# A change to a kernel

A Trainium2 kernel in raw Bass. Each change is traced through the code before it is run; then its result is given, and at the end why.

## The inputs

From the reference program:

~~~python
kernel_name = 'mk_perceiver_d2_seqx_r8_b15bf7'
~~~

The reference program's inputs, by name, type and shape:

~~~text
x: float32 [1, 64, 128]
ctx_1024: float32 [1, 6272, 128]
L0_xattn_Wq: float32 [128, 128]
L0_xattn_bq: float32 [128]
L0_xattn_Wk: float32 [128, 128]
L0_xattn_bk: float32 [128]
L0_xattn_Wv: float32 [128, 128]
L0_xattn_bv: float32 [128]
L0_xattn_Wo: float32 [128, 128]
L0_xattn_bo: float32 [128]
L0_attn_Wq: float32 [16, 64, 128]
L0_attn_bq: float32 [16, 64]
L0_attn_Wk: float32 [16, 64, 128]
L0_attn_bk: float32 [16, 64]
L0_attn_Wv: float32 [16, 64, 128]
L0_attn_bv: float32 [16, 64]
L0_attn_proj: float32 [1024, 128]
L0_ffn_router_w: float32 [128, 8]
L0_ffn_w1: float32 [8, 128, 128]
L0_ffn_w2: float32 [8, 128, 128]
L0_ffn_shared_gate_up: float32 [128, 256]
L0_ffn_shared_down: float32 [128, 128]
L0_ffn_shared_gate_w: float32 [128, 1]
L1_xattn_Wq: float32 [128, 128]
L1_xattn_bq: float32 [128]
L1_xattn_Wk: float32 [128, 128]
L1_xattn_bk: float32 [128]
L1_xattn_Wv: float32 [128, 128]
L1_xattn_bv: float32 [128]
L1_xattn_Wp: float32 [128, 128]
L1_xattn_bp: float32 [128]
L1_xattn_q_gamma: float32 [8]
L1_xattn_q_beta: float32 [8]
L1_xattn_k_gamma: float32 [8]
L1_xattn_k_beta: float32 [8]
L1_attn_qkv_w: float32 [384, 128]
L1_attn_qkv_b: float32 [384]
L1_attn_proj_w: float32 [128, 128]
L1_attn_proj_b: float32 [128]
L1_ffn_gate_w: float32 [128, 32]
L1_ffn_shared_gate_w: float32 [128, 256]
L1_ffn_shared_up_w: float32 [128, 256]
L1_ffn_shared_down_w: float32 [256, 128]
L1_ffn_routed_gate_w: float32 [32, 128, 256]
L1_ffn_routed_up_w: float32 [32, 128, 256]
L1_ffn_routed_down_w: float32 [32, 256, 128]
~~~

## The kernel

This version passes the check below. Parts that the changes do not touch are left out, as marked.

~~~python
from contextlib import ExitStack
import numpy as np
import concourse.bass as bass
from concourse import mybir
F32 = mybir.dt.float32
F32R = mybir.dt.float32r
U32 = mybir.dt.uint32
ALU = mybir.AluOpType
ACT = mybir.ActivationFunctionType
AX = mybir.AxisListType.X
P = 128
T = 64
D = 128
S = 6272
H = 16
DH = D // H
NG = 4
HG = H // NG
GC = HG * DH
GQ = HG * T
NT = S // P
BT = 4
NB = -(-NT // BT)
CW = BT * P
AUG = DH + 1
# ... lines 26 to 28 left out
E0, E1 = 8, 32
# ... lines 30 to 55 left out
SLOTS = slot_list()
EARLY_SLOTS = 2
def slots_of_steps():
    out, at = [], EARLY_SLOTS
# ... lines 60 to 69 left out
READS_OF_LAYER = NB + uses(SLOTS)
def bank(s, p=0):
# ... lines 72 to 74 left out
def reads_before(l, s):
    return l * READS_OF_LAYER + NB + uses(SLOTS[:s])
# ... lines 77 to 83 left out
DONE = {"out": 4, "ln1": 6, "qk": 10, "v": 14, "probs": 16, "z": 16, "ln2": 18, "ffn": 24, "h": STEPS, "ln3": STEPS}
# ... lines 85 to 88 left out
    at = c + KEYS_AHEAD
# ... lines 90 to 101 left out
HE_CHUNKS = [(0, 2), (2, 8), (8, 16), (16, 24), (24, E1)]
# ... lines 103 to 107 left out
CONST = [("ident", P, P), ("avg", P, P), ("sel", P, 2 * AUG), ("fold", P, T), ("hmask", QROWS, HG),
         ("headmask", P, H), ("causal", P, T), ("iota", P, E1), ("cos", T, DH), ("sin", T, DH),
         ("qgb", QROWS, 2), ("kgb", P, 2), ("x", T, D)]
ROWS = [("bv0", T, D), ("bo0", T, D), ("bv1", T, D), ("bp1", T, D), ("bproj1", T, D), ("bqkv1", T, 3 * D)]
SMALL1 = [("wv1", P, D), ("wp1", P, D), ("wproj1", P, D), ("gate1", P, E1)]
RAW1 = [("wk1", P, D), ("wq1", P, D), ("cen", P, P), ("cen3", P, NG * QROWS), ("bk1", P, 1), ("bq1x3", QROWS, NG)]
TAIL1 = [("wqkv1", P, 3 * D), ("sgu1", P, 2 * F1), ("sdown1", P, 2 * D)]
# ... lines 115 to 118 left out
assert (E1 - NEAR) * EW <= words("first") + words("early") + words("late")
def perceiver(nc, ctxT, packs, experts, out):
    with ExitStack() as ctx:
        def sb(name, shape, dt=F32):
            return ctx.enter_context(nc.sbuf_tensor(name, shape, dt))
        def sem(name):
            return ctx.enter_context(nc.semaphore(name))
        ps = ctx.enter_context(nc.psum_tensor("ps", [P, 8, 512], F32))
        arena = sb("arena", [P, 3 * S])
        ctx_sb, khi, klo = arena[:, 0:S], arena[:, S:2 * S], arena[:, 2 * S:3 * S]
        kst = sb("kst", [P, 2, S], F32R)
        qst = sb("qst", [P, NG, GQ], F32R)
        vaug = sb("vaug", [P, NT, H, AUG])
        prob = sb("prob", [P, PROBS, BT * GQ])
        w0 = sb("w0", [P, words("first") + words("early") + words("late")])
        consts = sb("consts", [P, words("const")])
        rows = sb("rows", [T, words("rows")])
        small1 = sb("small1", [P, words("small1")])
        wk1c = sb("wk1c", [P, D])
        wq1c = sb("wq1c", [P, D])
        qgb1 = sb("qgb1", [P, 2])
        spread = sb("spread", [P, P])
        qsel = sb("qsel", [P, COPIES + 1])
        bk1c = sb("bk1c", [P, 1])
        bk1g = sb("bk1g", [P, 1])
        bq1c = sb("bq1c", [P, 1])
        y = sb("y", [T, D])
        yT2 = sb("yT2", [P, 2 * T])
        attT = sb("attT", [P, T])
        avsb = sb("avsb", [P, GQ])
        eps_col = sb("eps_col", [P, 1])
        mx = sb("mx", [P, 2, NB])
        mtop = sb("mtop", [P, 2])
        mhl = sb("mhl", [P, 2, GC])
        st6 = sb("st6", [T, 6])
        mv = sb("mv", [T, 2])
        lnv = sb("lnv", [T, 1])
# ... lines 156 to 161 stand in the diff
                "small1": (small1, 0), "raw1": (w0, late_at),
                "tail1": (arena, NEAR * EW)}
        for pack, items in PACKS.items():
            t, at = base[pack]
            for name, r, w in items:
                view[name] = t[0:r, at:at + w]
                at += w
        ident = view["ident"]
        yT = yT2[:, 0:T]
        x = view["x"]
        flat = prob.rearrange("p a b -> p (a b)")
        scratch = flat[:, 2048:3072]
# ... lines 174 to 180 stand in the diff
        vflat = vaug.rearrange("p t h a -> p (t h a)")
        f1_mask, f1_x, f1_h1 = (vflat[:, k * E1 * T:(k + 1) * E1 * T].rearrange("p (e q) -> p e q", e=E1) for k in range(3))
        f1_he = (f1_x, f1_h1)
        f1_u, f1_sig, f1_h = (flat[0:T, k * 2 * F1:(k + 1) * 2 * F1].rearrange("p (w f) -> p w f", w=2) for k in range(3))
        f1_hT, y2, f1_row = flat[:, 1536:1792], flat[:, 1792:1920], flat[:, 1920:1984]
        def expert(e):
# ... lines 187 to 204 left out
        max_read = sem("max_read")
# ... lines 206 to 223 left out
        def ev(name):
            if name not in once:
                once[name] = sem(name)
            return once[name]
        block = ctx.enter_context(nc.Block())
        @block.sync
        def _(sp):
# ... lines 231 to 234 left out
            def stack(l, g, k):
# ... lines 236 to 243 left out
                for c, low in enumerate(KEY_COPIES):
                    sp.dma_start(kst[c:P:COPIES, G % 2, a:b].bitcast(F32),
                                 (klo if low else khi)[g * GC:(g + 1) * GC, a:b]).then_inc(in_stack[G % 2][k], 16)
# ... lines 247 to 291 left out
        def _(pool):
# ... lines 293 to 297 left out
            nc.gpsimd.memset(vaug[:, :, :, DH], 1.0).then_inc(v_ones, 1)
# ... lines 299 to 309 left out
            for c in range(NB):
                a, b = c * CW, c * CW + width(c)
                pool.wait_ge(k_rstd, c + 1)
                nc.gpsimd.tensor_tensor(klo[:, a:b], klo[:, a:b], khi[:, a:b], ALU.mult).then_inc(k_scaled, 1)
        @block.scalar
        def _(act):
            n = [0]
            def link(ins):
                n[0] += 1
                ins.then_inc(act_step, 1)
                act.wait_ge(act_step, n[0])
            act.dma_start(consts[:, :], packs["const"]).then_inc(in_pack["const"], 16)
            nc.scalar.preload_act_table_set("natural_log_exp_and_others")
            def v_out(l, c):
                k = tiles(c)
                act.wait_ge(v_proj, l * NB + c + 1)
                nc.scalar.activation(vaug[:, BT * c:BT * c + k, :, 0:DH],
                                     ps[:, v_bank(l, c), 0:k * D].rearrange("p (t h d) -> p t h d", t=k, h=H),
                                     ACT.Copy).then_inc(v_set, 1)
# ... lines 329 to 334 left out
            def keys_until(n):
                for step in range(key_step[0], n):
                    c = step // 2
                    if step % 2 == 0 and c < NB:
                        a, b = c * CW, c * CW + width(c)
                        act.wait_ge(k_proj, NB + c + 1)
                        nc.scalar.activation(klo[:, a:b], ps[:, c % 2, 0:width(c)], ACT.Identity, bias=bk1g[:, 0:1],
                                             scale=view["kgb"][:, 0:1])
                        nc.scalar.activation(khi[:, a:b], ps[:, c % 2, 0:width(c)], ACT.Square,
                                             bias=bk1c[:, 0:1]).then_inc(k_sq, 1)
                    if step % 2 and c >= 1:
# ... lines 346 to 349 left out
                        nc.scalar.activation(khi[:, a:b], khi[:, a:b], ACT.Exp, scale=-0.5).then_inc(k_rstd, 1)
                    key_step[0] = step + 1
            def exps(l):
                for g in range(NG):
                    for i in range(NB):
# ... lines 355 to 360 left out
                        nc.scalar.activation(prob[:, B % PROBS, :].rearrange("p (u c) -> p u c", u=2)[:, :, 0:w],
                                             ps[:, b0:b0 + 2, 0:w], ACT.Exp, scale=XSCALE).then_inc(exp_done, 1)
# ... lines 363 to 365 left out
            def norm_std(tag):
                act.wait_ge(ln_var, nth(tag))
                link(nc.scalar.activation(lnv[:, 0:1], mv[:, 1:2], ACT.Ln, bias=eps_col[0:T, 0:1]))
                nc.scalar.activation(rstd[:, 0:1], lnv[:, 0:1], ACT.Exp, scale=-0.5).then_inc(ln_std, 1)
# ... lines 370 to 386 left out
            nc.scalar.activation(sa_s[:], sa_s[:], ACT.Exp, scale=SD ** -0.5).then_inc(ev("sa0_exp"), 1)
            keys_until(ACT_DONE["exp"])
            act.wait_ge(ev("sa0_v"), 1)
            nc.scalar.activation(sa_v[0:T, :], ps[0:T, 4:6, :].rearrange("p a b -> p (a b)"),
                                 ACT.Copy).then_inc(ev("sa0_vs"), 1)
# ... lines 392 to 396 left out
            nc.scalar.activation(stat[:, 0:E0], ps[:, 6, 0:E0], ACT.Exp, bias=stat[:, 8:9], accum_out=stat[:, 9:10])
            nc.scalar.activation(stat[:, 10:11], ps[:, 6, E0:E0 + 1], ACT.Tanh, scale=0.5).then_inc(ev("ffn0_exp"), 1)
            act.wait_ge(ev("ffn0_hidden"), 1)
            nc.scalar.activation(f0_sig[:], ps[:, 4:6, :].rearrange("p a b -> p (a b)")[:, 0:SL * F0],
                                 ACT.Tanh, scale=0.5).then_inc(ev("ffn0_sig"), 1)
# ... lines 402 to 407 left out
            nc.scalar.activation(q_n[:, 0:T], ps[:, 6, 0:T], ACT.Square, bias=bq1c[:, 0:1]).then_inc(ev("q1_sq"), 1)
            act.wait_ge(ev("q1_var"), 1)
            link(nc.scalar.activation(q_n[:, T:2 * T], ps[:, 6, T:2 * T], ACT.Ln, bias=eps_col[:, 0:1]))
            nc.scalar.activation(q_n[:, T:2 * T], q_n[:, T:2 * T], ACT.Exp, scale=-0.5).then_inc(ev("q1_std"), 1)
            for c in range(1, NB - LAST_V):
# ... lines 413 to 422 stand in the diff
            nc.scalar.activation(stat[0:T, 8:9], stat[0:T, 0:1], ACT.Tanh, scale=0.5).then_inc(ev("top1_tanh"), 1)
            act.wait_ge(ev("ffn1_shared"), 1)
            nc.scalar.activation(f1_sig[:, 1, :], ps[0:T, 5, 0:F1], ACT.Tanh, scale=0.5).then_inc(ev("shared_tanh"), 1)
            act.wait_ge(ev("top1_score"), 1)
            act.wait_ge(ev("ffn1_gu"), 1)
            nc.scalar.activation(f1_sig[:, 0, :], ps[0:T, 4, 0:F1], ACT.Tanh, scale=stat[0:T, 11:12]).then_inc(ev("ffn1_sig"), 1)
        @block.vector
        def _(dve):
            n = [0]
            def link(ins):
                n[0] += 1
                ins.then_inc(dve_step, 1)
                dve.wait_ge(dve_step, n[0])
            V = nc.vector
            def norm(tag, copies=1):
# ... lines 438 to 441 left out
                V.tensor_scalar(y[:, :], x, mv[:, 0:1], rstd[:, 0:1], ALU.subtract, ALU.mult).then_inc(ln_y, 1)
                dve.wait_ge(ln_ps, nth(tag))
                V.tensor_copy(yT2[:, 0:copies * T].rearrange("p (c t) -> p c t", t=T),
                              ps[:, 7, 0:T].unsqueeze(1).to_broadcast([P, copies, T])).then_inc(ln_yT, 1)
            def stack_queries(rows):
                V.tensor_copy(q_b.bitcast(F32R), rows)
                link(V.tensor_scalar(q_a, rows, qsel[:, 2:3], None, ALU.mult))
                for h in range(HG):
                    r = slice(h * GC, (h + 1) * GC)
                    last = V.scalar_tensor_tensor(qst[r, :, h * T:(h + 1) * T], q_b[r, :].rearrange("p (g q) -> p g q", g=NG),
                                                  qsel[r, COPIES:COPIES + 1], q_a[r, :].rearrange("p (g q) -> p g q", g=NG),
                                                  ALU.mult, ALU.add)
                last.then_inc(q_ready, 1)
            def max_pair(l, k):
                dve.wait_ge(max_made, l * MADE_OF_LAYER + k + 1)
                V.tensor_reduce(mx[:, :, k], ps[:, pair_bank(k):pair_bank(k) + 2, 0:width(k)], AX, ALU.max).then_inc(max_read, 1)
            def max_slot(l, s):
                kind, g, k = SLOTS[s]
                dve.wait_ge(max_made, made(l, s) + 1)
                if kind == "max":
                    for p in range(2):
                        V.reduce_max(mx[:, p, k:k + 1], ps[:, bank(s, p), 0:width(k)], AX).then_inc(max_read, 1)
# ... lines 464 to 466 left out
                for p in range(2):
                    r, c = slice(p * HALF, p * HALF + GC), slice(p * P, (p + 1) * P)
                    V.tensor_tensor(qst[r, g, c], qst[r, g, c].bitcast(F32), ps[r, bank(s), 0:P],
                                    ALU.subtract).then_inc(shift_ready, 1)
                dve.wait_ge(shift_ready, 2 * (NG * l + g + 1))
                dve.sem_inc(max_read, 1)
            def shift(reads):
                dve.wait_ge(max_read, reads)
                link(V.tensor_reduce(mtop[:, :], mx[:, :, :], AX, ALU.max))
                hi, lo = (mhl[:, :, r] for r in SHIFT_ROWS)
                link(V.tensor_copy(hi.bitcast(F32R), mtop[:, :]))
                V.tensor_tensor(lo.bitcast(F32R), mtop[:, :], hi, ALU.subtract).then_inc(shift_cols, 1)
            def copy_acc(G):
# ... lines 480 to 482 left out
                V.tensor_copy(avsb[:, :], ps[:, ACC, 0:GQ]).then_inc(acc_copied, 1)
            key_step = [0]
            def keys_until(n):
                for c in range(key_step[0], min(n, NB)):
                    a, b = c * CW, c * CW + width(c)
                    dve.wait_ge(k_scaled, c + 1)
                    V.tensor_scalar(khi[:, a:b].bitcast(F32R), klo[:, a:b], view["kgb"][:, 1:2], None,
                                    ALU.add).then_inc(k_full, 1)
                    dve.wait_ge(k_full, NB + c + 1)
                    V.scalar_tensor_tensor(klo[:, a:b], klo[:, a:b], view["kgb"][:, 1:2], khi[:, a:b],
                                           ALU.add, ALU.subtract).then_inc(k_split, 1)
                    key_step[0] = c + 1
            def split(c):
                a, b = c * CW, c * CW + width(c)
                dve.wait_ge(k_full, c + 1)
                V.scalar_tensor_tensor(klo[:, a:b], ps[:, c % 2, 0:width(c)], view["bk0"], khi[:, a:b],
                                       ALU.add, ALU.subtract).then_inc(k_split, 1)
            def cross(l):
# ... lines 501 to 505 left out
                shift(reads_before(l, 0))
                for s in range(EARLY_SLOTS):
                    max_slot(l, s)
                for n, (front, back) in enumerate(STEP_SLOTS):
                    g, j = divmod(n, len(STEPS_OF_GROUP))
                    for s in front + back:
# ... lines 512 to 517 stand in the diff
                        V.tensor_copy(bk1c[:, :], ps[:, 7, D:D + 1])
                        V.tensor_tensor(bk1g[:, :], ps[:, 7, D:D + 1], view["kgb"][:, 0:1], ALU.mult)
                        V.tensor_copy(bq1c[:, :], ps[:, 7, D + 1:D + 2])
                        V.tensor_copy(qgb1[0:QROWS, :], view["qgb"])
# ... lines 522 to 535 stand in the diff
                link(V.tensor_tensor(x, ps[0:T, 6, 128:256], x, ALU.add))
            def shifted_scores(tag):
                s3 = sa_s[:].rearrange("p (j k) -> p j k", k=T)
                scores3 = ps[:, 6, :].rearrange("p (j k) -> p j k", k=T)
                dve.wait_ge(ev(f"{tag}_scores"), 1)
                link(V.tensor_reduce(stat[:, 0:8], scores3, AX, ALU.max))
                V.tensor_tensor(s3, scores3, stat[:, 0:8].unsqueeze(2).to_broadcast([P, 8, T]),
                                ALU.subtract).then_inc(ev(f"{tag}_shifted"), 1)
            def turned(tag, half):
                dve.wait_ge(ev(f"{tag}_pT"), half + 1)
                V.tensor_copy(sa_pT[0:T, half * 512:(half + 1) * 512], ps[0:T, 4 + half, :]).then_inc(ev(f"{tag}_pTs"), 1)
            V.memset(eps_col[:, :], EPS).then_inc(ev("eps_set"), 1)
            V.memset(qst[:, :, :].bitcast(F32), 0.0)
            V.memset(mhl[:, :, :], 0.0)
            dve.wait_ge(in_pack["const"], 16)
            V.memset(q_d, 0.0)
            V.tensor_reduce(q_n[:, 0:GC], ident.rearrange("p (g j) -> p j g", g=NG), AX, ALU.max)
# ... lines 553 to 558 stand in the diff
            dve.wait_ge(in_pack["first"], 16)
            split(0)
            dve.wait_ge(in_pack["early"], 16)
            dve.wait_ge(ev("q0_ps"), 1)
            link(V.tensor_copy(q_n[:, T:T + 1], ps[:, 6, GQ + T:GQ + T + 1]))
            for g in range(NG):
                r = slice(g * GC, (g + 1) * GC)
                last = V.tensor_scalar(q_d[r, g * T:(g + 1) * T], ps[r, 6, GQ:GQ + T], q_n[r, T:T + 1], None, ALU.add)
            last.then_inc(ev("q0_n"), 1)
            dve.wait_ge(ev("q0_rows"), 1)
            stack_queries(ps[:, 6, 0:GQ])
            for c in range(1, KEYS_AHEAD):
# ... lines 571 to 577 stand in the diff
            q3 = sa_q[:].rearrange("p (j c) -> p j c", j=NP_)
            for hh in range(2):
                r = slice(64 * hh, 64 * hh + 64)
                V.tensor_tensor(q3[r, :, r], ps[r, 4, :].rearrange("p (j q) -> p j q", q=T),
                                view["bqa"][r].unsqueeze(2).to_broadcast([64, NP_, T]), ALU.add)
            V.tensor_tensor(sa_k[:].rearrange("p (j q) -> p j q", q=T), ps[:, 5, :].rearrange("p (j q) -> p j q", q=T),
                            view["bka"].unsqueeze(2).to_broadcast([P, NP_, T]), ALU.add).then_inc(ev("sa0_qk"), 1)
            keys_until(HI_DONE["scores"])
            shifted_scores("sa0")
            s3 = sa_s[:].rearrange("p (j k) -> p j k", k=T)
            dve.wait_ge(ev("sa0_exp"), 1)
            link(V.tensor_reduce(stat[:, 8:16], s3, AX, ALU.add))
            link(V.reciprocal(stat[:, 8:16], stat[:, 8:16]))
            V.tensor_tensor(s3, s3, stat[:, 8:16].unsqueeze(2).to_broadcast([P, 8, T]),
                            ALU.mult).then_inc(ev("sa0_probs"), 1)
            turned("sa0", 0)
            turned("sa0", 1)
            keys_until(HI_DONE["z"])
            dve.wait_ge(ev("sa0_z"), 1)
            V.tensor_tensor(sa_k[:].rearrange("p (h q) -> p h q", h=SH), ps[:, 6, :].rearrange("p (h q) -> p h q", h=SH),
                            view["bva"].unsqueeze(2).to_broadcast([P, SH, T // 2]), ALU.add).then_inc(ev("sa0_zT"), 1)
            dve.wait_ge(ev("sa0_proj"), 1)
            link(V.scalar_tensor_tensor(x, ps[0:T, 7, 0:D], SD ** -0.5, x, ALU.mult, ALU.add))
            norm("ln2", 2)
            dve.wait_ge(ev("ffn0_logits"), 1)
            lg = stat[:, 16:16 + E0]
            link(V.tensor_copy(lg, ps[:, 6, 0:E0]))
            link(V.max(stat[:, 24:32], lg))
            V.tensor_scalar(stat[:, 8:9], stat[:, 24:25], -1.0, None, ALU.mult).then_inc(ev("ffn0_negmax"), 1)
            link(V.max_index(idx8[:, :], stat[:, 24:32], lg))
            link(V.tensor_copy(stat[:, 32:34], idx8[:, 0:2]))
            link(V.tensor_scalar(stat[:, 40:48], view["iota"][:, 0:E0], stat[:, 32:33], None, ALU.is_equal))
            link(V.scalar_tensor_tensor(stat[:, 40:48], view["iota"][:, 0:E0], stat[:, 33:34], stat[:, 40:48],
                                        ALU.is_equal, ALU.add))
            dve.wait_ge(ev("ffn0_exp"), 1)
            link(V.reciprocal(stat[:, 9:10], stat[:, 9:10]))
            link(V.tensor_scalar(stat[:, 9:10], stat[:, 9:10], 0.5, None, ALU.mult))
            wt = stat[:, 56:56 + SL]
            V.scalar_tensor_tensor(wt[0:T, :], stat[0:T, 0:SL], stat[0:T, 9:10], stat[0:T, 40:40 + SL],
                                   ALU.mult, ALU.mult)
            V.scalar_tensor_tensor(wt[T:P, 0:E0 - SL], stat[T:P, SL:E0], stat[T:P, 9:10], stat[T:P, 40 + SL:48],
                                   ALU.mult, ALU.mult)
            link(V.tensor_scalar(wt[T:P, SL - 2:SL - 1], stat[T:P, 10:11], 0.25, 0.25, ALU.mult, ALU.add))
            dve.wait_ge(ev("ffn0_sig"), 1)
            for k in range(SL):
                r = slice(0, P if k < SL - 1 else T)
                sl = f0_sig[r, k * F0:(k + 1) * F0]
                last = V.tensor_scalar(sl, sl, wt[r, k:k + 1], wt[r, k:k + 1], ALU.mult, ALU.add)
            link(last)
            hid = ps[:, 4:6, :].rearrange("p a b -> p (a b)")
            up = slice((SL - 1) * F0, SL * F0)
            V.tensor_tensor(f0_h[0:T, up], hid[0:T, up], f0_sig[0:T, up], ALU.mult)
            link(V.tensor_tensor(f0_h[:, 0:(SL - 1) * F0], hid[:, 0:(SL - 1) * F0], f0_sig[:, 0:(SL - 1) * F0], ALU.mult))
            shared = slice((SL - 2) * F0, (SL - 1) * F0)
            V.tensor_tensor(f0_h[T:P, shared], hid[T:P, up], f0_h[T:P, shared], ALU.mult).then_inc(ev("ffn0_h"), 1)
# ... lines 633 to 639 left out
            link(V.tensor_tensor(x, ps[0:T, 4, 0:D], x, ALU.add))
# ... lines 641 to 643 left out
            link(V.scalar_tensor_tensor(q_n[:, 0:T], ps[:, 6, 0:T], bq1c[:, 0:1], q_n[:, T:2 * T], ALU.add, ALU.mult))
            for g in range(NG):
                r = slice(g * GC, (g + 1) * GC)
                last = V.tensor_scalar(q_d[r, g * T:(g + 1) * T], q_n[r, 0:T], qgb1[r, 0:1], qgb1[r, 1:2], ALU.mult, ALU.add)
            last.then_inc(ev("q1_n"), 1)
            dve.wait_ge(ev("shift_zero"), 2)
# ... lines 650 to 660 stand in the diff
            V.tensor_tensor(r1, qk, view["cos"].unsqueeze(1).to_broadcast([T, 2 * H, DH]), ALU.mult)
            V.tensor_tensor(r2[:, :, 0:half], qk[:, :, half:DH],
                            view["sin"][:, 0:half].unsqueeze(1).to_broadcast([T, 2 * H, half]), ALU.mult)
            link(V.tensor_tensor(r2[:, :, half:DH], qk[:, :, 0:half],
                                 view["sin"][:, half:DH].unsqueeze(1).to_broadcast([T, 2 * H, half]), ALU.mult))
            V.tensor_tensor(s1_r[:, 0:2 * D], s1_r[:, 0:2 * D], s1_r[:, 2 * D:4 * D], ALU.add).then_inc(ev("sa1_rope"), 1)
# ... lines 667 to 684 stand in the diff
            y4 = y[:, :].rearrange("p (j u a) -> p j u a", u=2, a=DH)
            for u in range(2):
                r = slice(64 * u, 64 * u + 64)
                last = V.tensor_tensor(y4[:, :, u, :], o[r, :, 0:DH], stat[r, 0:8].unsqueeze(2).to_broadcast([T, 8, DH]), ALU.mult)
            last.then_inc(ev("sa1_o"), 1)
            dve.wait_ge(ev("sa1_oT"), 1)
            V.tensor_copy(attT[:, :], ps[:, 6, 0:T]).then_inc(ev("sa1_oTs"), 1)
            dve.wait_ge(ev("sa1_proj"), 1)
# ... lines 693 to 700 stand in the diff
            V.tensor_copy(stat[0:T, 9:10], idx8[0:T, 0:1]).then_inc(ev("top1_index"), 1)
            dve.wait_ge(ev("index_row"), 1)
            link(V.tensor_copy(f1_row, ps[:, 7, 0:T]))
            for e in range(E1):
                V.scalar_tensor_tensor(f1_x[:, e, :], f1_row, view["iota"][:, e:e + 1], yT[:, :],
                                       ALU.is_equal, ALU.mult).then_inc(ev("ffn1_x"), 1)
            dve.wait_ge(ev("top1_tanh"), 1)
            link(V.tensor_scalar(stat[0:T, 10:11], stat[0:T, 8:9], 0.5, 0.5, ALU.mult, ALU.add))
            V.tensor_scalar(stat[0:T, 11:12], stat[0:T, 10:11], 0.5, None, ALU.mult).then_inc(ev("top1_score"), 1)
            link(V.tensor_tensor(stat[0:T, 12:13], stat[0:T, 10:11], stat[0:T, 10:11], ALU.mult))
            dve.wait_ge(ev("shared_tanh"), 1)
            V.tensor_copy(f1_u[:, 1, :], ps[T:P, 5, 0:F1])
            link(V.tensor_scalar(f1_sig[:, 1, :], f1_sig[:, 1, :], 0.5, 0.5, ALU.mult, ALU.add))
            link(V.tensor_tensor(f1_h[:, 1, :], ps[0:T, 5, 0:F1], f1_sig[:, 1, :], ALU.mult))
            V.tensor_tensor(f1_h[:, 1, :], f1_h[:, 1, :], f1_u[:, 1, :], ALU.mult).then_inc(ev("shared_h"), 1)
            EC = 8
            for c in range(E1 // EC):
                es = slice(c * EC, (c + 1) * EC)
                V.tensor_tensor(f1_mask[:, es, :], f1_row.unsqueeze(1).to_broadcast([P, EC, T]),
                                view["iota"][:, es].unsqueeze(2).to_broadcast([P, EC, T]), ALU.is_equal)
# ... lines 721 to 723 left out
            link(V.tensor_scalar(f1_sig[:, 0, :], f1_sig[:, 0, :], 0.5, 0.5, ALU.mult, ALU.add))
            link(V.scalar_tensor_tensor(f1_h[:, 0, :], ps[0:T, 4, 0:F1], stat[0:T, 12:13], f1_sig[:, 0, :],
                                        ALU.mult, ALU.mult))
            V.tensor_tensor(f1_h[:, 0, :], f1_h[:, 0, :], f1_u[:, 0, :], ALU.mult).then_inc(ev("ffn1_h"), 1)
# ... lines 728 to 731 left out
            for a, b in HE_CHUNKS:
                for k in range(2):
                    last = V.tensor_tensor(f1_he[k][:, a:b, :], f1_mask[:, a:b, :],
                                           f1_hT[:, k * T:(k + 1) * T].unsqueeze(1).to_broadcast([P, b - a, T]), ALU.mult)
# ... lines 736 to 739 left out
            V.tensor_tensor(x, ps[0:T, 4, 0:D], x, ALU.add).then_inc(ev("out_ready"), 1)
        @block.tensor
        def _(pe):
            mm = nc.tensor.matmul
            def one(out_, lhsT, rhs, start=True, stop=True):
                return mm(out_, lhsT, rhs, start=start, stop=stop, skip_group_check=True)
# ... lines 746 to 754 left out
            def keep_busy(n, free=0):
                for _ in range(n):
                    one(ps[:, free, 0:2 * P], ident, view["sel"][:, 0:1].to_broadcast([P, 2 * P]))
            def yT_of(tag):
                pe.wait_ge(ln_y, nth(tag))
                nc.tensor.transpose(ps[:, 7, 0:T], y[:, :], ident[0:T, 0:T]).then_inc(ln_ps, 1)
# ... lines 761 to 776 left out
            def v_chunk(l, c, w):
                if v_user(l, c) is not None:
# ... lines 779 to 787 left out
            def half_scores(G, k, banks):
                a, b = k * CW, k * CW + width(k)
                for p in range(2):
                    r = slice(p * HALF, (p + 1) * HALF)
                    last = one(ps[:, banks[p], 0:width(k)], qst[r, G % NG, p * P:(p + 1) * P], kst[r, G % 2, a:b])
                last.then_inc(max_made, 1)
            def max_pair(l, k):
                stack_there(NG * l, k)
                if k >= 2:
                    pe.wait_ge(max_read, l * READS_OF_LAYER + k - 1)
                half_scores(NG * l, k, (pair_bank(k), pair_bank(k) + 1))
            def max_slot(l, s):
                kind, g, k = SLOTS[s]
                G = NG * l + g
                if kind == "max":
                    stack_there(G, k)
                    pe.wait_ge(max_read, reads_before(l, 0) + max(0, uses(SLOTS[:s]) - 1))
# ... lines 805 to 807 left out
                pe.wait_ge(max_read, reads_before(l, 0) + max(0, uses(SLOTS[:s]) - 2))
                for p in range(2):
                    last = one(ps[p * HALF:p * HALF + GC, bank(s), 0:P], mhl[:, p, :], ident)
                last.then_inc(max_made, 1)
            def scores(G, i):
# ... lines 813 to 819 left out
                elif G % NG == NG - 1 and i == 2:
                    pe.wait_ge(max_read, (G // NG + 1) * READS_OF_LAYER)
                elif score_user(B) is not None:
                    pe.wait_ge(exp_done, score_user(B) + 1)
                for t in range(tiles(i)):
                    a = (BT * i + t) * P
                    for p in range(2):
                        r = slice(p * HALF, (p + 1) * HALF)
# ... lines 828 to 830 left out
            def weighted(G, i):
# ... lines 832 to 836 left out
                for p in range(2):
                    for t in range(tiles(i)):
                        h = HG * g + 2 * p
                        last = one(ps[32 * t:32 * t + 2 * AUG, ACC, p * P:(p + 1) * P],
# ... lines 841 to 844 left out
            def gather(G):
                g = G % NG
                pe.wait_ge(acc_copied, G + 1)
                for h in range(HG):
                    c = GQ + (HG * g + h) * AUG
                    last = one(ps[0:T, ACC, c:c + AUG], avsb[:, h * T:(h + 1) * T],
                               view["sel"][:, (h % 2) * AUG:(h % 2 + 1) * AUG], start=False)
                last.then_inc(o_ready, 1)
            def cross(l, wv):
# ... lines 854 to 857 left out
                for n, (front, back) in enumerate(STEP_SLOTS):
# ... lines 859 to 867 left out
                    for m, s in enumerate(back):
                        max_slot(l, s)
                        if l == 0 and n == 0:
                            if m == 0:
                                pe.wait_ge(v_set, NB - 1)
                            keep_busy(2, 3)
                    for G, i in before:
# ... lines 875 to 880 stand in the diff
                        one(ps[:, 7, 0:D], view["wk1"], view["cen"])
                        one(ps[:, 7, D:D + 1], view["cen"], view["bk1"])
                        for q in range(NG):
                            one(ps[q * GC:(q + 1) * GC, 7, D + 1:D + 2], view["cen"][0:QROWS, 0:GC], view["bq1x3"][:, q:q + 1])
                        one(ps[QROWS:P, 7, D + 2:D + 4], ident[0:QROWS, 0:GC], view["qgb"])
                        one(ps[:, 7, D + 4:2 * D + 4], view["wq1"], view["cen"]).then_inc(ev("l1_ps"), 1)
                    before = here
                for G, i in before:
                    weighted(G, i)
                gather(G0 + NG - 1)
            def cross_out(w, tag):
                pe.wait_ge(ev(f"{tag}_att"), 1)
                nc.tensor.transpose(ps[:, 6, 0:T], y[:, :], ident[0:T, 0:T]).then_inc(ev(f"{tag}_attps"), 1)
                pe.wait_ge(ev(f"{tag}_attT"), 1)
                one(ps[0:T, 6, 128:256], attT[:, :], w).then_inc(ev(f"{tag}_proj"), 1)
            def causal_mask():
                one(ps[:, 6, :], ident, view["causal"].unsqueeze(1).to_broadcast([P, 8, T]), stop=False)
            def turn_probs(tag, ready, steps=0, busy=0):
                pe.wait_ge(ev(ready), 1)
                for j in range(8):
                    last = nc.tensor.transpose(ps[0:T, 4 + j // 4, (j % 4) * P:(j % 4 + 1) * P], sa_s[:, j * T:(j + 1) * T], ident)
                    if j % 4 == 3:
                        last.then_inc(ev(f"{tag}_pT"), 1)
                keys_until(steps)
                keep_busy(busy)
                pe.wait_ge(ev(f"{tag}_pTs"), 2)
# ... lines 907 to 911 left out
            for g in range(NG):
                r = slice(g * GC, (g + 1) * GC)
                one(ps[r, 6, GQ:GQ + T], view["wq0x3"][:, g * QROWS:g * QROWS + GC], yT[:, :])
            for g in range(NG):
                r = slice(g * GC, (g + 1) * GC)
                last = one(ps[r, 6, GQ + T:GQ + T + 1], ident[0:QROWS, 0:GC], view["bq0x3"][:, g:g + 1])
            last.then_inc(ev("q0_ps"), 1)
            for c in range(-KEYS_AHEAD, NB):
                if 0 < c + KEYS_AHEAD < NB:
                    key_chunk(0, c + KEYS_AHEAD, view["wk0"])
                if c == 1 - KEYS_AHEAD:
                    pe.wait_ge(ev("q0_n"), 1)
                    pe.wait_ge(ev("spread"), 1)
                    one(ps[:, 6, 0:GQ], spread[:, :], q_d).then_inc(ev("q0_rows"), 1)
# ... lines 926 to 934 left out
            cross_out(view["wo0"], "x0")
            keys_until(DONE["ln1"])
            yT_of("ln1")
            pe.wait_ge(in_pack["late"], 16)
            for w, bnk in (("wqa", 4), ("wka", 5)):
                for h in range(SH):
                    last = one(ps[64 * (h % 2):64 * (h % 2) + 64, bnk, (h // 2) * T:(h // 2 + 1) * T],
                               view[w][:, h * SD:(h + 1) * SD], yT[:, :])
            last.then_inc(ev("sa0_q"), 1)
            causal_mask()
            keys_until(DONE["qk"])
            pe.wait_ge(ev("sa0_qk"), 1)
            for j in range(NP_):
                last = one(ps[:, 6, j * T:(j + 1) * T], sa_q[:, j * P:(j + 1) * P], sa_k[:, j * T:(j + 1) * T],
                           start=False)
            last.then_inc(ev("sa0_scores"), 1)
            for k in range(2):
                last = one(ps[0:T, 4 + k, :], yT[:, :], view["wva"][:, k * 512:(k + 1) * 512])
            last.then_inc(ev("sa0_v"), 1)
            keys_until(DONE["v"])
            turn_probs("sa0", "sa0_probs", DONE["probs"])
            pe.wait_ge(ev("sa0_vs"), 1)
            for h in range(SH):
                for u in range(2):
                    q0 = (h // 2) * P + (h % 2) * T
                    last = one(ps[64 * u:64 * u + 64, 6, h * (T // 2):(h + 1) * (T // 2)],
                               sa_v[0:T, h * SD:(h + 1) * SD], sa_pT[0:T, q0 + u:q0 + T:2])
# ... lines 962 to 973 left out
            for a, b in ((0, 512), (512, SL * F0)):
                for hh in range(2):
                    last = one(hid[64 * hh:64 * hh + 64, a:b], yT[:, :], view["w1"][:, hh * SL * F0 + a:hh * SL * F0 + b])
# ... lines 977 to 979 left out
            nc.tensor.transpose(ps[:, 6, 64:64 + T], f0_h[0:T, (SL - 1) * F0:SL * F0], ident[0:T, 0:T])
            for k in range(SL - 1):
                last = nc.tensor.transpose(ps[:, 7, k * P:(k + 1) * P], f0_h[:, k * F0:(k + 1) * F0], ident)
# ... lines 983 to 985 left out
            for e in range(E0 + 1):
                hh, k = e // SL, e % SL
                last = one(ps[0:T, 4, 0:D], f0_hT[:, k * P + hh * T:k * P + hh * T + T],
# ... lines 989 to 996 left out
            one(ps[:, 6, 0:T], wq1c[:, :], yT[:, :]).then_inc(ev("q1_ps"), 1)
# ... lines 998 to 1004 left out
            one(ps[:, 6, GQ:2 * GQ], spread[:, :], q_d).then_inc(ev("q1_rows"), 1)
            v_chunk(1, 5, view["wv1"])
            v_chunk(1, 6, view["wv1"])
            keep_busy(2)
            pe.wait_ge(q_ready, 2)
            for c in range(NB):
                max_pair(1, c)
                if c in (3, 7, 11, 12):
                    v_chunk(1, 7 + (3, 7, 11, 12).index(c), view["wv1"])
                else:
                    keep_busy(1)
            cross(1, view["wv1"])
# ... lines 1017 to 1045 stand in the diff
            nc.tensor.transpose(ps[:, 6, 0:T], y[:, :], ident[0:T, 0:T]).then_inc(ev("sa1_oT"), 1)
            pe.wait_ge(ev("sa1_oTs"), 1)
            one(ps[0:T, 6, 128:256], attT[:, :], view["wproj1"]).then_inc(ev("sa1_proj"), 1)
            keep_busy(3)
            yT_of("ln5")
            one(ps[0:T, 6, 0:E1], yT[:, :], view["gate1"]).then_inc(ev("ffn1_logits"), 1)
            keep_busy(2)
            pe.wait_ge(ev("top1_index"), 1)
            one(ps[:, 7, 0:T], stat[0:T, 9:10].to_broadcast([T, P]), ident[0:T, 0:T]).then_inc(ev("index_row"), 1)
            for hh in range(2):
                last = one(ps[64 * hh:64 * hh + 64, 5, 0:F1], yT[:, :], view["sgu1"][:, hh * F1:(hh + 1) * F1])
# ... lines 1057 to 1059 left out
            for e in range(E1):
                pe.wait_ge(ev("ffn1_x"), e + 1)
                for hh in range(2):
                    last = one(ps[64 * hh:64 * hh + 64, 4, 0:F1], f1_x[:, e, :], expert(e)[:, hh * F1:(hh + 1) * F1],
                               start=(e == 0), stop=(e == E1 - 1))
            last.then_inc(ev("ffn1_gu"), 1)
            pe.wait_ge(ev("shared_h"), 1)
            for k in range(2):
                last = nc.tensor.transpose(ps[:, 6, P + k * T:P + (k + 1) * T], f1_h[:, 1, k * P:(k + 1) * P], ident[0:T, 0:T])
            last.then_inc(ev("shared_hT"), 1)
            pe.wait_ge(ev("ffn1_h"), 1)
            for k in range(2):
                last = nc.tensor.transpose(ps[:, 7, P + k * T:P + (k + 1) * T], f1_h[:, 0, k * P:(k + 1) * P], ident[0:T, 0:T])
# ... lines 1073 to 1077 left out
            for e in range(E1):
# ... lines 1079 to 1081 left out
                for k in range(2):
                    last = one(ps[64 * k:64 * k + 64, 5, 0:D], f1_he[k][:, e, :],
                               expert(e)[:, 2 * F1 + k * D:2 * F1 + (k + 1) * D], start=False, stop=(e == E1 - 1))
# ... lines 1085 to 1087 left out
def _constants():
    c = {}
    head = np.arange(P) // DH
    same = (head[:, None] == head[None, :]).astype(np.float32) / DH
    cen = np.eye(P, dtype=np.float32) - same
    c["ident"] = np.eye(P, dtype=np.float32)
    c["avg"] = same
    c["cen"] = cen
    c["cen3"] = np.concatenate([np.tile(cen[:, g * GC:(g + 1) * GC], (1, 3)) for g in range(NG)], axis=1)
    r = np.arange(P) % 32
    c["sel"] = (r[:, None] == np.arange(2 * AUG)[None, :]).astype(np.float32)
    c["fold"] = (np.arange(P)[:, None] % T == np.arange(T)[None, :]).astype(np.float32)
    c["hmask"] = ((np.arange(QROWS)[:, None] % GC) // DH == np.arange(HG)[None, :]).astype(np.float32)
    c["headmask"] = (head[:, None] == np.arange(H)[None, :]).astype(np.float32)
    q, k = np.arange(P)[:, None] % T, np.arange(T)[None, :]
    c["causal"] = np.where(k > q, np.float32(-1e30), np.float32(0)).astype(np.float32)
    c["iota"] = np.tile(np.arange(E1, dtype=np.float32), (P, 1))
    half = DH // 2
    freqs = np.float32(1.0) / np.float32(10000.0) ** (np.arange(half, dtype=np.float32) / np.float32(half))
# ... lines 1107 to 1113 left out
def _layout(i):
    a = dict(_constants())
    rep = lambda v: np.broadcast_to(v[None, :], (T, v.shape[0]))
    g3 = lambda w: np.concatenate([np.tile(w[:, g * GC:(g + 1) * GC], (1, 3)) for g in range(NG)], axis=1)
    b3 = lambda b: np.tile(b.reshape(NG, GC).T, (3, 1))
# ... lines 1119 to 1132 left out
    for n, m in (("bv0", "L0_xattn_bv"), ("bo0", "L0_xattn_bo"), ("bv1", "L1_xattn_bv"), ("bp1", "L1_xattn_bp"),
# ... lines 1134 to 1148 left out
        at = 0
# ... lines 1150 to 1170 left out
~~~

## The check

Each version is built for the chip and then run in the instruction-level simulator with its race detector on. The run must end, and the outputs must be finite and agree with the reference within bounds. A version can fail by a data race, a semaphore race, a deadlock, NaN or inf, wrong values, a read of memory that it has not written, or a refusal by the build. The simulator fills memory that was never written with NaN and refuses most reads of bytes that still belong to an earlier tile.

## Change 1, to the kernel above

~~~diff
--- before.py
+++ after.py
@@ -156,6 +156,7 @@
         rstd = sb("rstd", [T, 1])
         stat = sb("stat", [P, 4 * 16])
         idx8 = sb("idx8", [P, 8], U32)
+        mask4 = sb("mask4", [P, HG])
         view = {}
         late_at = words("first") + words("early")
         base = {"first": (w0, 0), "early": (w0, words("first")), "late": (w0, late_at), "const": (consts, 0), "rows": (rows, 0),
@@ -174,7 +175,8 @@
         q_a, q_b, q_d, q_n = (scratch[:, k * GQ:(k + 1) * GQ] for k in range(4))
         sa_q, sa_k, sa_s = flat[:, 0:1024], flat[:, 1024:1536], flat[:, 1536:2048]
         sa_pT, sa_v = flat[:, 0:1024], scratch[:, 0:1024]
-        s1_qk, s1_r = scratch[0:T, 0:2 * D], scratch[0:T, 2 * D:6 * D]
+        s1_r = scratch[0:T, 2 * D:6 * D]
+        s1_km = sa_q[:, 0:GQ]
         s1_v = sa_k[0:T, 0:H * AUG].rearrange("p (h a) -> p h a", a=AUG)
         SL = (E0 + 2) // 2
         f0_sig, f0_h, f0_hT = (flat[:, k * SL * F0:(k + 1) * SL * F0] for k in range(3))
@@ -413,10 +415,12 @@
                 v_out(1, c)
             exps(1)
             norm_std("ln4")
-            act.wait_ge(ev("sa1_shifted"), 1)
-            nc.scalar.activation(sa_s[:], sa_s[:], ACT.Exp, scale=DH ** -0.5).then_inc(ev("sa1_exp"), 1)
+            for u in range(2):
+                half = sa_s[:, u * 4 * T:(u + 1) * 4 * T]
+                act.wait_ge(ev("sa1_shifted"), u + 1)
+                nc.scalar.activation(half, half, ACT.Exp, scale=DH ** -0.5).then_inc(ev("sa1_exp"), 1)
             act.wait_ge(ev("sa1_pT"), 2)
-            nc.scalar.activation(sa_pT[0:T, 512:1024], ps[0:T, 5, :], ACT.Copy).then_inc(ev("sa1_pTs"), 1)
+            nc.scalar.activation(sa_pT[0:T, 512:1024], ps[0:T, 5, :], ACT.Copy).then_inc(ev("sa1_pTs1"), 1)
             norm_std("ln5")
             nc.scalar.preload_act_table_set("exp_and_others")
             act.wait_ge(ev("top1"), 1)
@@ -512,6 +516,12 @@
                         max_slot(l, s)
                     if j == 0 and g >= 1:
                         copy_acc(G0 + g - 1)
+                    if l == 1 and g == NG - 1 and j == 1:
+                        dve.wait_ge(ev("bias1_T"), 1)
+                        V.tensor_copy(attT[:, :], ps[:, 7, 0:T]).then_inc(ev("bias1_Ts"), 1)
+                        link(V.tensor_tensor(x, x, view["bp1"], ALU.add))
+                        dve.wait_ge(ev("bias1_out"), 1)
+                        link(V.tensor_tensor(x, ps[0:T, 7, D:2 * D], x, ALU.add))
                     if l == 0 and g == NG - 1 and j == 1:
                         dve.wait_ge(ev("l1_ps"), 1)
                         V.tensor_copy(wk1c[:, :], ps[:, 7, 0:D])
@@ -522,14 +532,18 @@
                         V.tensor_copy(qgb1[QROWS:P, :], ps[QROWS:P, 7, D + 2:D + 4]).then_inc(ev("l1_wk"), 1)
                         V.tensor_copy(wq1c[:, :], ps[:, 7, D + 4:2 * D + 4]).then_inc(ev("l1_weights"), 1)
                 copy_acc(G0 + NG - 1)
-            def cross_out(l, bv, bo, tag):
+            def cross_out(l, tag, bv=None, bo=None):
                 dve.wait_ge(o_ready, NG * (l + 1))
                 o = ps[0:T, ACC, GQ:GQ + H * AUG].rearrange("p (h a) -> p h a", a=AUG)
                 link(V.reciprocal(stat[0:T, 0:H], o[:, :, DH]))
                 att = y[:, :].rearrange("p (h a) -> p h a", a=DH)
-                link(V.tensor_tensor(att, o[:, :, 0:DH], stat[0:T, 0:H].unsqueeze(2).to_broadcast([T, H, DH]), ALU.mult))
-                V.tensor_tensor(y[:, :], y[:, :], bv, ALU.add).then_inc(ev(f"{tag}_att"), 1)
-                link(V.tensor_tensor(x, x, bo, ALU.add))
+                att_ins = V.tensor_tensor(att, o[:, :, 0:DH], stat[0:T, 0:H].unsqueeze(2).to_broadcast([T, H, DH]), ALU.mult)
+                if bv is not None:
+                    link(att_ins)
+                    V.tensor_tensor(y[:, :], y[:, :], bv, ALU.add).then_inc(ev(f"{tag}_att"), 1)
+                    link(V.tensor_tensor(x, x, bo, ALU.add))
+                else:
+                    att_ins.then_inc(ev(f"{tag}_att"), 1)
                 dve.wait_ge(ev(f"{tag}_attps"), 1)
                 V.tensor_copy(attT[:, :], ps[:, 6, 0:T]).then_inc(ev(f"{tag}_attT"), 1)
                 dve.wait_ge(ev(f"{tag}_proj"), 1)
@@ -553,6 +567,7 @@
             link(V.tensor_reduce(qsel[:, 0:COPIES], ident.rearrange("p (j c) -> p c j", c=COPIES), AX, ALU.max))
             V.tensor_copy(spread.rearrange("p (j c) -> p j c", c=COPIES),
                           q_n[:, 0:GC].unsqueeze(2).to_broadcast([P, GC, COPIES])).then_inc(ev("spread"), 1)
+            V.tensor_reduce(mask4[:, :], view["headmask"].rearrange("p (g j) -> p j g", g=NG), AX, ALU.max)
             link(V.tensor_tensor(qsel[:, COPIES:], qsel[:, 0:1], qsel[:, 1:2], ALU.add))
             link(V.tensor_tensor(qsel[:, COPIES:], qsel[:, COPIES:], qsel[:, 2:3], ALU.subtract))
             norm("ln0")
@@ -571,7 +586,7 @@
                 split(c)
             cross(0)
             dve.wait_ge(in_pack["rows"], 16)
-            cross_out(0, view["bv0"], view["bo0"], "x0")
+            cross_out(0, "x0", view["bv0"], view["bo0"])
             norm("ln1")
             dve.wait_ge(ev("qbd_zero"), 1)
             dve.wait_ge(ev("sa0_q"), 1)
@@ -650,11 +665,10 @@
             dve.wait_ge(ev("q1_rows"), 1)
             stack_queries(ps[:, 6, GQ:2 * GQ])
             cross(1)
-            cross_out(1, view["bv1"], view["bp1"], "x1")
+            cross_out(1, "x1")
             norm("ln4")
             dve.wait_ge(ev("sa1_qkps"), 1)
-            link(V.tensor_tensor(s1_qk, ps[0:T, 4, 0:2 * D], view["bqkv1"][:, 0:2 * D], ALU.add))
-            qk = s1_qk.rearrange("p (h a) -> p h a", a=DH)
+            qk = ps[0:T, 4, 0:2 * D].rearrange("p (h a) -> p h a", a=DH)
             r1 = s1_r[:, 0:2 * D].rearrange("p (h a) -> p h a", a=DH)
             r2 = s1_r[:, 2 * D:4 * D].rearrange("p (h a) -> p h a", a=DH)
             half = DH // 2
@@ -667,18 +681,21 @@
             link(V.tensor_tensor(x, x, view["bproj1"], ALU.add))
             dve.wait_ge(ev("sa1_qkT"), 1)
             V.tensor_copy(attT[:, :], ps[:, 7, 0:T])
-            for hh in range(2):
-                V.tensor_tensor(sa_q[:, hh * 512:(hh + 1) * 512].rearrange("p (h k) -> p h k", k=T),
-                                ps[:, 7, T:2 * T].unsqueeze(1).to_broadcast([P, H // 2, T]),
-                                view["headmask"][:, hh * H // 2:(hh + 1) * H // 2].unsqueeze(2).to_broadcast([P, H // 2, T]),
-                                ALU.mult).then_inc(ev("sa1_qk"), 1)
+            V.tensor_tensor(s1_km.rearrange("p (j k) -> p j k", k=T), ps[:, 7, T:2 * T].unsqueeze(1).to_broadcast([P, HG, T]),
+                            mask4[:, :].unsqueeze(2).to_broadcast([P, HG, T]), ALU.mult).then_inc(ev("sa1_qk"), 1)
             V.memset(s1_v[:, :, DH], 1.0)
             dve.wait_ge(ev("sa1_vps"), 1)
-            V.tensor_tensor(s1_v[:, :, 0:DH], ps[0:T, 5, 0:D].rearrange("p (h a) -> p h a", a=DH),
-                            view["bqkv1"][:, 2 * D:3 * D].rearrange("p (h a) -> p h a", a=DH),
-                            ALU.add).then_inc(ev("sa1_vs"), 1)
-            shifted_scores("sa1")
-            turned("sa1", 0)
+            V.tensor_copy(s1_v[:, :, 0:DH], ps[0:T, 5, 0:D].rearrange("p (h a) -> p h a", a=DH)).then_inc(ev("sa1_vs"), 1)
+            dve.wait_ge(ev("sa1_scores"), 1)
+            for u in range(2):
+                js = slice(u * H // 4, (u + 1) * H // 4)
+                s3 = sa_s[:].rearrange("p (j k) -> p j k", k=T)[:, js, :]
+                scores3 = ps[:, 6, :].rearrange("p (j k) -> p j k", k=T)[:, js, :]
+                link(V.tensor_reduce(stat[:, js], scores3, AX, ALU.max))
+                V.tensor_tensor(s3, scores3, stat[:, js].unsqueeze(2).to_broadcast([P, H // 4, T]),
+                                ALU.subtract).then_inc(ev("sa1_shifted"), 1)
+            dve.wait_ge(ev("sa1_pT"), 1)
+            V.tensor_copy(sa_pT[0:T, 0:512], ps[0:T, 4, :]).then_inc(ev("sa1_pTs0"), 1)
             dve.wait_ge(ev("sa1_av"), 1)
             o = ps[:, 7, 0:H // 2 * AUG].rearrange("p (j a) -> p j a", a=AUG)
             link(V.reciprocal(stat[:, 0:8], o[:, :, DH]))
@@ -693,8 +710,7 @@
             link(V.tensor_tensor(x, ps[0:T, 6, 128:256], x, ALU.add))
             norm("ln5")
             dve.wait_ge(ev("ffn1_logits"), 1)
-            lg = stat[0:T, 16:16 + E1]
-            link(V.tensor_copy(lg, ps[0:T, 6, 0:E1]))
+            lg = ps[0:T, 6, 0:E1]
             V.max(stat[0:T, 0:8], lg).then_inc(ev("top1"), 1)
             dve.wait_ge(ev("top1"), 1)
             link(V.max_index(idx8[0:T, :], stat[0:T, 0:8], lg))
@@ -875,6 +891,12 @@
                         weighted(G, i)
                     if j == 1 and g >= 1:
                         gather(G0 + g - 1)
+                    if l == 1 and g == NG - 1 and j == 1:
+                        pe.wait_ge(max_read, 2 * READS_OF_LAYER)
+                        nc.tensor.transpose(ps[:, 7, 0:T], view["bv1"], ident[0:T, 0:T]).then_inc(ev("bias1_T"), 1)
+                    if l == 1 and g == NG - 1 and j == 2:
+                        pe.wait_ge(ev("bias1_Ts"), 1)
+                        one(ps[0:T, 7, D:2 * D], attT[:, :], view["wp1"]).then_inc(ev("bias1_out"), 1)
                     if l == 0 and g == NG - 1 and j == 1:
                         pe.wait_ge(in_pack["raw1"], 16)
                         pe.wait_ge(max_read, READS_OF_LAYER)
@@ -1017,29 +1039,42 @@
             keep_busy(2)
             cross_out(view["wp1"], "x1")
             keep_busy(4)
+            for bnk, a, b in ((4, 0, 2 * D), (5, 2 * D, 3 * D)):
+                one(ps[0:T, bnk, 0:b - a], ident[0:T, 0:T], view["bqkv1"][:, a:b], stop=False)
             yT_of("ln4")
             pe.wait_ge(in_pack["tail1"], 16)
-            one(ps[0:T, 4, 0:2 * D], yT[:, :], view["wqkv1"][:, 0:2 * D]).then_inc(ev("sa1_qkps"), 1)
-            one(ps[0:T, 5, 0:D], yT[:, :], view["wqkv1"][:, 2 * D:3 * D]).then_inc(ev("sa1_vps"), 1)
+            one(ps[0:T, 4, 0:2 * D], yT[:, :], view["wqkv1"][:, 0:2 * D], start=False).then_inc(ev("sa1_qkps"), 1)
+            one(ps[0:T, 5, 0:D], yT[:, :], view["wqkv1"][:, 2 * D:3 * D], start=False).then_inc(ev("sa1_vps"), 1)
             causal_mask()
-            keep_busy(2)
+            keep_busy(1)
             pe.wait_ge(ev("sa1_rope"), 1)
             for k in range(2):
                 last = nc.tensor.transpose(ps[:, 7, k * T:(k + 1) * T], s1_r[:, k * D:(k + 1) * D], ident[0:T, 0:T])
             last.then_inc(ev("sa1_qkT"), 1)
-            keep_busy(2)
-            for hh in range(2):
-                pe.wait_ge(ev("sa1_qk"), hh + 1)
-                last = one(ps[64 * hh:64 * hh + 64, 6, :], attT[:, :], sa_q[:, hh * 512:(hh + 1) * 512], start=False)
+            keep_busy(1)
+            pe.wait_ge(ev("sa1_qk"), 1)
+            for r in (0, 2, 1, 3):
+                rows4 = slice(r * GC, (r + 1) * GC)
+                last = one(ps[64 * (r // 2):64 * (r // 2) + 64, 6, (r % 2) * GQ:(r % 2 + 1) * GQ], attT[rows4, :], s1_km[rows4, :],
+                           start=False)
             last.then_inc(ev("sa1_scores"), 1)
-            keep_busy(4)
-            turn_probs("sa1", "sa1_exp", busy=1)
+            keep_busy(3)
+            for u in range(2):
+                pe.wait_ge(ev("sa1_exp"), u + 1)
+                for j in range(4 * u, 4 * u + 4):
+                    last = nc.tensor.transpose(ps[0:T, 4 + u, (j % 4) * P:(j % 4 + 1) * P], sa_s[:, j * T:(j + 1) * T], ident)
+                last.then_inc(ev("sa1_pT"), 1)
             pe.wait_ge(ev("sa1_vs"), 1)
-            for h in range(H):
-                hh, j = h // 8, h % 8
-                u = 64 * (h % 2)
-                last = one(ps[u:u + 64, 7, (h // 2) * AUG:(h // 2 + 1) * AUG], sa_pT[0:T, j * P + hh * T:j * P + hh * T + T],
-                           s1_v[:, h, :])
+            for j in range(8):
+                if j == 0:
+                    pe.wait_ge(ev("sa1_pTs0"), 1)
+                if j == 4:
+                    pe.wait_ge(ev("sa1_pTs1"), 1)
+                for hh in range(2):
+                    h = 8 * hh + j
+                    u = 64 * (h % 2)
+                    last = one(ps[u:u + 64, 7, (h // 2) * AUG:(h // 2 + 1) * AUG], sa_pT[0:T, j * P + hh * T:j * P + hh * T + T],
+                               s1_v[:, h, :])
             last.then_inc(ev("sa1_av"), 1)
             keep_busy(1)
             pe.wait_ge(ev("sa1_o"), 1)
~~~

### Trace

1. The hunks in order.
- New tile `mask4` [128, 4].
- `s1_qk` goes; `s1_km = sa_q[:, 0:GQ]` is `flat[:, 0:256]`.
- ScalarE: the layer-1 exp splits into halves on `sa1_shifted` 1, 2; its copy of bank 5 now increments `sa1_pTs1`.
- VectorE `cross`: at l=1, g=3, j=1, bank 7 is copied to `attT`; `bp1` and `ps[0:T, 7, D:2*D]` are added to `x`; semaphores `bias1_T`, `bias1_Ts`, `bias1_out`.
- `cross_out`: biases optional; its two calls change.
- A reduce of `headmask` into `mask4`.
- Rope reads `qk` from bank 4.
- One masked product into `s1_km`; `s1_v` becomes a copy; max and shift in halves; `sa1_pTs0`.
- `lg` is read from bank 6.
- TensorE `cross`: a transpose of `bv1` at j=1, a matmul with `wp1` at j=2, both into bank 7.
- TensorE tail: bias seeds in banks 4 and 5; four score matmuls of 32 rows into bank 6; transposes in halves; the value loop reordered.

2. `mask4`. `headmask[p, h]` is 1 where p//8 == h. With h = 4g + j, the max over g gives `mask4[p, j]` = 1 where (p//8) % 4 == j. The reduce has no increment, but the next line is a `link` on the same in-order queue, and the first read comes many links later. The write precedes the read.

3. Bias path, waits. TensorE at j=1 waits `max_read >= 2 * READS_OF_LAYER`. Can VectorE sit on `bias1_T` before giving those reads? Its block stands after `for s in front + back: max_slot(l, s)` of the same step, and TensorE's block stands after its own `back` slots. Both meet if all slots end by step (3, 1). `scores` waits for the same total at `G % NG == NG - 1 and i == 2`, which indicates that the slots end by then; the slot table itself is left out. VectorE then blocks on `bias1_out`, given at TensorE's j=2. Before that point TensorE needs `acc_copied` for group 6, which VectorE gives at j=0, so `gather` at j=1 is served. Whether a step j=2 exists depends on `STEPS_OF_GROUP`, which is left out. No cycle appears in the printed lines.

4. Bias path, memory. The transpose writes `ps[:, 7, 0:64]` after every max read. VectorE copies it after `bias1_T`. The matmul writes `ps[0:64, 7, 128:256]` after `bias1_Ts`, so the bank is free of the reader. VectorE reads it after `bias1_out`. The next write of `attT`, in `cross_out`, follows that wait. TensorE reads `bv1` from `rows`; its later waits follow VectorE's `in_pack["rows"]` wait. The sum is (att + bv)·wp + bp = att·wp + bv·wp + bp, and `bv1` is replicated over T rows, so `attT.T @ wp1` gives bv·wp in every row. Values agree, provided nothing else uses bank 7 at j=2, where lines 828 to 830 are left out.

5. Bias seeds. They follow `cross_out`, where TensorE waited `x1_att`; VectorE gives that after `o_ready` 8 and after its reads of `o`. All exps precede the last `weighted`. The seed has `start=True` in bank 4, columns 0:256, and bank 5, columns 0:128, partitions 0:64. Between seed and projection come only a transpose into bank 7 and waits, so the written-bits stay set and `start=False` accumulates. If `ACC` is bank 4 or 5, its readers `copy_acc` and `att_ins` finished before `x1_att`. The accumulation holds.

6. Rope. Each of the three products takes one PSUM input and one SBUF input, which is legal, all after `sa1_qkps`. Bank 4 is next written by the transposes after `sa1_exp`, which follows `sa1_rope` by chain. Bank 5's reader, the `sa1_vs` copy, precedes the `link` in the u=0 trip, so `sa1_exp` 2 covers it.

7. Score values. For r, rows 32r:32r+32 hold heads 4r..4r+3; `s1_km` column block j keeps head 4r+j. Outputs: r=0 goes to partitions 0:64, columns 0:256; r=1 to 0:64, 256:512; r=2 to 64:128, 0:256; r=3 to 64:128, 256:512. The old layout put head 8hh+j at half hh, block j; the new gives head 4r+j' at half r//2, block 4(r%2)+j', the same place. `causal_mask` set the bits over the bank. `attT` is copied just before the instruction that increments `sa1_qk`, on the same queue.

8. Score bank use. The operands `attT[rows4, :]` and `s1_km[rows4, :]` start at partitions 0, 64, 32, 96 in issue order. The Trainium skill, "TensorE: Matmul & The Clock Gate", states that the operands' start partition picks the row tile and that matmuls in distinct row groups run concurrently, starting a few ns apart. Its statement that they finish in program order does not exclude overlap. Are two row tiles writing one bank and quadrant?
- r=0: row tile 0, bank 6, quadrants 0 and 1.
- r=2: row tile 64, bank 6, quadrants 2 and 3.
- r=1: row tile 32, bank 6, quadrants 0 and 1.
- r=3: row tile 96, bank 6, quadrants 2 and 3.
The order (0, 2, 1, 3) separates neighbours only. r=0 and r=1 are different row tiles of the same 32-row mode in the same bank and quadrants, and the loop holds no wait: the single `pe.wait_ge(ev("sa1_qk"), 1)` stands before it, the single increment after it. Each streams 256 columns, far longer than the start offset. The Trainium skill, "PSUM — Partial Sum Buffer", states that different row tiles cannot use one bank at the same time, that software must synchronise them, and that disjoint columns do not avoid a collision. The old loop contracted over all 128 rows, one row tile. The pair r=0, r=1, and likewise r=2, r=3, is an unordered PSUM bank conflict.

9. Softmax halves. js is 0:4, then 4:8; `stat[:, js]` and the `sa_s` halves (0:256, 256:512) are disjoint. ScalarE waits 1, then 2, from one in-order source. Transposes j=0..3 read `sa_s[0:256]` into bank 4, j=4..7 the rest into bank 5. VectorE reads bank 4 while TensorE writes bank 5, different banks.

10. Value loop. `sa_pT[0:T, 0:512]` overwrites `s1_km`, after `sa1_pT` and thus after the scores. j=0..3 read columns below 512, j=4..7 columns 512 and up, matching `sa1_pTs0` and `sa1_pTs1`, one producer each. h=0, 8, 1, 9 up to 15 each write their own columns as single groups from row tile 0. Bank 7's earlier readers end at `sa1_qk`.

11. `lg` in PSUM. `V.max` and `max_index` read bank 6 after `ffn1_logits`; `stat[0:T, 0:8]` is in SBUF, so one input is PSUM. The next TensorE write to bank 6 waits `shared_h`, later on VectorE.

12. Weighing. Steps 2 to 7 and 9 to 11 close on printed lines, apart from the slot table and step count of step 3, which leave a possible deadlock unshown, and lines 828 to 830 of step 4, which are left out. Step 8 is present on every run: four row tiles write bank 6 in pairs on shared quadrants with no wait between them. The forecast is a failure by PSUM bank conflict at the third score matmul, r=1 against r=0.

Verdict before the run: it fails with a data race (chance of passing: 30 in 100).

### Result

The version failed with a data race.

~~~text
PsumBankConflict: PSUM bank conflict (core 0): PE WRITE(ps) and the earlier PE WRITE(ps) both use PSUM bank 6, partitions 0-31, and nothing orders them: the earlier instruction is PE instruction #2133 and engine PE is only synchronized with PE instructions through #2131. PSUM collision: two Tensor Engine matmuls from different row tiles (stationary operands at SBUF partitions 0 and 32, tiling mode 32x64) write the same PSUM bank quadrant (partitions 0-63 and 0-63) without ordering. The PE array runs different row tiles of one tiling mode concurrently; on trn2 this is NRT error 1004 (PSUM_COLLISION) at 4 or more fp32 columns per matmul and silently wrong sums at 1-2 columns.
Prior Instruction I-4313 :  PE Matmult wait:S[sa1_qk]>=1 out=[dt.float32@ps_set+3072:[[4096, 64], [1, 256]]] in=[dt.float32@prob_set:[[3072, 32], [1, 256]], dt.float32@attT_set:[[64, 32], [1, 64]]] start_tensor_calc=False stop_tensor_calc=True tile_size=(32, 64) tile_position=(0, 0) 
Current Instruction I-4315 :  PE Matmult out=[dt.float32@ps_set+3328:[[4096, 64], [1, 256]]] in=[dt.float32@prob_set+98304:[[3072, 32], [1, 256]], dt.float32@attT_set+2048:[[64, 32], [1, 64]]] start_tensor_calc=False stop_tensor_calc=True tile_size=(32, 64) tile_position=(32, 0) 
~~~

## Trying a fix

Step 8 of the trace found this. The prior I-4313 is r=0 (row tile 0, columns 0:256), the current I-4315 is r=1 (row tile 32, offset 3328 - 3072 = 256), both in bank 6, partitions 0-63. A wait must separate the first pair from the second; r=2 and r=3 need it too.

~~~diff
--- before.py
+++ after.py
@@ -687,5 +687,5 @@
             dve.wait_ge(ev("sa1_vps"), 1)
             V.tensor_copy(s1_v[:, :, 0:DH], ps[0:T, 5, 0:D].rearrange("p (h a) -> p h a", a=DH)).then_inc(ev("sa1_vs"), 1)
-            dve.wait_ge(ev("sa1_scores"), 1)
+            dve.wait_ge(ev("sa1_scores"), 4)
             for u in range(2):
                 js = slice(u * H // 4, (u + 1) * H // 4)
@@ -1055,8 +1055,9 @@
             pe.wait_ge(ev("sa1_qk"), 1)
             for r in (0, 2, 1, 3):
+                if r == 1:
+                    pe.wait_ge(ev("sa1_scores"), 2)
                 rows4 = slice(r * GC, (r + 1) * GC)
-                last = one(ps[64 * (r // 2):64 * (r // 2) + 64, 6, (r % 2) * GQ:(r % 2 + 1) * GQ], attT[rows4, :], s1_km[rows4, :],
-                           start=False)
-            last.then_inc(ev("sa1_scores"), 1)
+                one(ps[64 * (r // 2):64 * (r // 2) + 64, 6, (r % 2) * GQ:(r % 2 + 1) * GQ], attT[rows4, :], s1_km[rows4, :],
+                    start=False).then_inc(ev("sa1_scores"), 1)
             keep_busy(3)
             for u in range(2):
~~~

The wait for 2 counts r=0 and r=2, so both have completed before r=1 and r=3 start; each concurrent pair keeps to different quadrants. The last two increments come after that wait, and VectorE waits for all 4, so no count is ambiguous and no new semaphore is taken. The run stopped at the scores, so the halved softmax, the value loop and the PSUM `lg` are untested; by steps 9 to 11 they hold. Chance of passing: 86 in 100.

The patched version passed the check.

The passing run confirms that the wait for 2 on `sa1_scores` orders r=0 and r=2 before r=1 and r=3, for the simulator; the patched version was not run on a chip. The patch cures the fault and gives up the overlap between the two pairs. The four score matmuls and the halved softmax stay. VectorE's wait for 4 matches four increments. No other printed place shows the slip.

## Why change 1 failed

The rule stands in the message and in the Trainium skill, "PSUM — Partial Sum Buffer": row tiles of one tiling mode run concurrently and must not write one bank quadrant unordered. Before the change, each score matmul contracted over all 128 rows of `attT`, a single row tile, so queue order was enough.

A chip would be harmed: at 256 columns, message and skill page give error 1004.

The trace in hindsight. Step 8 decided it and named the reported pair. One clause of step 10, that the heads "each write their own columns", is false: heads 2k and 2k+1 write the same columns of bank 7, `(h // 2) * AUG` on, and are kept apart by their partition halves, `u = 64 * (h % 2)`; its conclusion stands.

Step 3 rested on the left-out slot table and `STEPS_OF_GROUP`, and step 4 on left-out score lines. The patched version leaves the bias blocks, their waits and the bias seeds unchanged, so its pass settles those doubts in the simulator. The second pair of step 8, r=3 against r=2, is the same fault by the same rule; the message does not name it, and the one wait of the patched version orders it too.

To carry over. When one matmul over 128 rows is split into matmuls whose operands start at different 32-partition offsets, list bank and quadrants for every pair of outputs, not only for neighbours in issue order. Two row tiles of one tiling mode that write one bank and quadrant need a wait or an explicit drain between them, or outputs in separate banks or quadrants; disjoint columns do not separate them.
